# Spreading DMA issue over the sync and scalar queues in the mode-load, mode-mixing and projection phases, with all mixing PSUM evacuation moved to the vector engine

A Trainium2 kernel in raw Bass, reviewed for correctness before it was run.

## The reference

~~~python
import numpy as np
import jax
import jax.numpy as jnp
def _softmax(x, axis=-1):
    return jax.nn.softmax(x, axis=axis)
def _gelu(x):
    return jax.nn.gelu(x, approximate=True)
def _silu(x):
    return jax.nn.silu(x)
def _sigmoid(x):
    return jax.nn.sigmoid(x)
def _layernorm(x, axis=-1, eps=1e-5):
    m = jnp.mean(x, axis=axis, keepdims=True)
    v = jnp.var(x, axis=axis, keepdims=True)
    return (x - m) / jnp.sqrt(v + eps)
def _scatter_add(tgt, idx, src, axis=0):
    return tgt.at[idx].add(src)
def _segment_sum(src, seg, n):
    return jax.ops.segment_sum(src, seg, n)
kernel_name = 'mk_conv_preact_d2_conv_nhwc64_85dc10'
def setup_inputs(seed: int = 0):
    np.random.seed(seed)
    _w = jnp.asarray
    def _rec_inputs():
        import jax
        import jax.numpy as jnp
        _gk = jax.random.key(seed)
        x = -0.000125 + 0.9999 * jax.random.normal(jax.random.fold_in(_gk, 1), (8, 256, 256, 64), jnp.float32)
        return x
    x = _rec_inputs()
    def _L0_conv_setup():
        import jax, jax.numpy as jnp
        import numpy as np
        MODES = 16
        DIMS = 2
        WIDTH = 64
        key = jax.random.key(seed)
        k1, k2, k3, k4 = jax.random.split(key, 4)
        scale = 1.0 / (np.sqrt(2.0) * WIDTH * WIDTH)
        bound = np.sqrt(1.0 / WIDTH)
        x = jax.random.normal(k1, (8, 256, 256, WIDTH), dtype=jnp.float32)
        conv = scale * jax.random.normal(k2, (2, MODES, MODES, WIDTH, WIDTH), dtype=jnp.float32)
        skip_kernel = jax.random.uniform(k3, (WIDTH, WIDTH), minval=-bound, maxval=bound, dtype=jnp.float32)
        skip_bias = jax.random.uniform(k4, (WIDTH,), minval=-bound, maxval=bound, dtype=jnp.float32)
        return {'x': x, 'conv': conv, 'skip_kernel': skip_kernel, 'skip_bias': skip_bias}
    _L0_conv_all = _L0_conv_setup()
    _L0_conv_in = {k: v for k, v in _L0_conv_all.items() if k in ('conv', 'skip_kernel', 'skip_bias', )}
    del _L0_conv_all
    def _L1_conv_setup():
        import jax, jax.numpy as jnp
        import numpy as np
        def _complex_matmul_2d(a, w):
            wr, wi = (w[..., 0], w[..., 1])
            ar, ai = (jnp.real(a), jnp.imag(a))
            out_r = jnp.einsum('bixy,ioxy->boxy', ar, wr) - jnp.einsum('bixy,ioxy->boxy', ai, wi)
            out_i = jnp.einsum('bixy,ioxy->boxy', ai, wr) + jnp.einsum('bixy,ioxy->boxy', ar, wi)
            return out_r + 1j * out_i
        key = jax.random.key(seed)
        ks = jax.random.split(key, 5)
        B, M, N, C, NM = (16, 256, 256, 64, 32)
        x = jax.random.normal(ks[0], (B, M, N, C), dtype=jnp.float32)
        fw_scale = 1.0 / (C * C) ** 0.5 * 0.5
        fw1 = jax.random.normal(ks[1], (C, C, NM, NM, 2), dtype=jnp.float32) * fw_scale
        fw2 = jax.random.normal(ks[2], (C, C, NM, NM, 2), dtype=jnp.float32) * fw_scale
        W = jax.random.normal(ks[3], (C, C), dtype=jnp.float32) * (1.0 / C ** 0.5)
        b = jnp.zeros((C,), dtype=jnp.float32)
        return {'x': x, 'fw1': fw1, 'fw2': fw2, 'W': W, 'b': b}
    _L1_conv_all = _L1_conv_setup()
    _L1_conv_in = {k: v for k, v in _L1_conv_all.items() if k in ('fw1', 'fw2', 'W', 'b', )}
    del _L1_conv_all
    return {
        "x": x,
        "L0_conv_conv": _L0_conv_in["conv"],
        "L0_conv_skip_kernel": _L0_conv_in["skip_kernel"],
        "L0_conv_skip_bias": _L0_conv_in["skip_bias"],
        "L1_conv_fw1": _L1_conv_in["fw1"],
        "L1_conv_fw2": _L1_conv_in["fw2"],
        "L1_conv_W": _L1_conv_in["W"],
        "L1_conv_b": _L1_conv_in["b"],
    }
def reference(x, L0_conv_conv, L0_conv_skip_kernel, L0_conv_skip_bias, L1_conv_fw1, L1_conv_fw2, L1_conv_W, L1_conv_b):
    import jax
    import jax.numpy as jnp
    def _L0_conv_ref(x, conv, skip_kernel, skip_bias):
        import jax, jax.numpy as jnp
        import numpy as np
        MODES = 16
        DIMS = 2
        WIDTH = 64
        spatial = x.shape[-DIMS - 1:-1]
        w = conv[0] + 1j * conv[1]
        x_ft = jnp.fft.rfftn(x, axes=(-3, -2))
        x_ft_trunc = x_ft[..., :MODES, :MODES, :]
        out_trunc = jnp.einsum('bxyi,xyio->bxyo', x_ft_trunc, w)
        out_ft = jnp.zeros(x_ft.shape[:-1] + (WIDTH,), dtype=x_ft.dtype)
        out_ft = out_ft.at[..., :MODES, :MODES, :].set(out_trunc)
        spectral = jnp.fft.irfftn(out_ft, s=spatial, axes=(-3, -2))
        skip = x @ skip_kernel + skip_bias
        return spectral + skip
    def _L1_conv_ref(x, fw1, fw2, W, b):
        import jax, jax.numpy as jnp
        import numpy as np
        def _complex_matmul_2d(a, w):
            wr, wi = (w[..., 0], w[..., 1])
            ar, ai = (jnp.real(a), jnp.imag(a))
            out_r = jnp.einsum('bixy,ioxy->boxy', ar, wr) - jnp.einsum('bixy,ioxy->boxy', ai, wi)
            out_i = jnp.einsum('bixy,ioxy->boxy', ai, wr) + jnp.einsum('bixy,ioxy->boxy', ar, wi)
            return out_r + 1j * out_i
        B, M, N, C = x.shape
        nm = fw1.shape[2]
        O = fw1.shape[1]
        xt = jnp.transpose(x, (0, 3, 1, 2))
        scale_fwd = jnp.sqrt(jnp.asarray(M * N, dtype=jnp.float32))
        x_ft = jnp.fft.rfft2(xt, s=(M, N)) / scale_fwd
        a = x_ft[:, :, :nm, :nm]
        blk1 = _complex_matmul_2d(a, fw1)
        blk2 = _complex_matmul_2d(a, fw2)
        out_ft = jnp.zeros((B, O, N, M // 2 + 1), dtype=x_ft.dtype)
        out_ft = out_ft.at[:, :, :nm, :nm].set(blk1)
        out_ft = out_ft.at[:, :, N - nm:, :nm].set(blk2)
        out = jnp.fft.irfft2(out_ft, s=(N, M))
        scale_bwd = jnp.sqrt(jnp.asarray(N * (M // 2 + 1), dtype=jnp.float32))
        out = out / scale_bwd
        out = jnp.transpose(out, (0, 2, 3, 1))
        res = out @ W + b
        return jax.nn.relu(res + out)
    def _gn(v, G=32, eps=1e-5):
        B_, H_, W_, C_ = v.shape
        g = v.reshape(B_, H_, W_, G, C_ // G)
        m = jnp.mean(g, axis=(1, 2, 4), keepdims=True)
        s = jnp.var(g, axis=(1, 2, 4), keepdims=True)
        return ((g - m) / jnp.sqrt(s + eps)).reshape(v.shape)
    def _ln_c(v, eps=1e-6):
        m = jnp.mean(v, axis=-1, keepdims=True)
        s = jnp.var(v, axis=-1, keepdims=True)
        return (v - m) / jnp.sqrt(s + eps)
    def _ln_t(v, eps=1e-5):
        m = jnp.mean(v, axis=-1, keepdims=True)
        s = jnp.var(v, axis=-1, keepdims=True)
        return (v - m) / jnp.sqrt(s + eps)
    def _to_tokens(v):
        B_, H_, W_, C_ = v.shape
        return v.reshape(B_, H_ * W_, C_)
    def _from_tokens(t, like):
        return t.reshape(like.shape)
    x = x + _L0_conv_ref(_gn(x), L0_conv_conv, L0_conv_skip_kernel, L0_conv_skip_bias)
    x = x + _L1_conv_ref(_gn(x), L1_conv_fw1, L1_conv_fw2, L1_conv_W, L1_conv_b)
    return x
_drawn_inputs = setup_inputs
def setup_inputs(seed=0):
    import zlib
    import numpy as np
    out = dict(_drawn_inputs(seed))
    spreads = {'L1_conv_b': (0.0, 0.1)}
    factors = {'L0_conv_conv': 200.0, 'L1_conv_fw1': 200.0, 'L1_conv_fw2': 200.0, 'L1_conv_W': 200.0}
    for name, (base, spread) in spreads.items():
        noise = np.random.default_rng([zlib.crc32(name.encode()), seed]).standard_normal(out[name].shape)
        drawn = base * np.exp(spread * noise) if base else spread * noise
        out[name] = jnp.asarray(drawn.astype(out[name].dtype))
    for name, factor in factors.items():
        out[name] = (out[name] * factor).astype(out[name].dtype)
    return out
~~~

## The kernel before

This version passed the check below.

Parts that the change does not touch are left out, as marked.

~~~python
from contextlib import ExitStack
import numpy as np
import concourse.bass as bass
from concourse import mybir
F32 = mybir.dt.float32
F16 = mybir.dt.float16
ALU = mybir.AluOpType
ACT = mybir.ActivationFunctionType
AX = mybir.AxisListType
N = 256
C = 64
P = 128
HALVES = N // P
K0 = 16
K1 = 32
EPS = 1e-5
CW = 16
QUADS = 4
ROW_W = 8
TURN_C = 4
KC = 4
OH = C // 2
class Memory:
    def __init__(self, nc):
        self.nc, self.stack = nc, ExitStack()
    def sb(self, name, shape, dt=F32):
        return self.stack.enter_context(self.nc.sbuf_tensor(name, shape, dt))
    def ps(self, name, shape, dt=F32):
        return self.stack.enter_context(self.nc.psum_tensor(name, shape, dt))
    def sem(self, name):
        return self.stack.enter_context(self.nc.semaphore(name))
# ... lines 32 to 35 left out
def load_constants(nc, pairs):
    with Memory(nc) as m:
        landed = m.sem("constants_landed")
        with nc.Block() as block:
            @block.sync
            def _(sp):
                for dst, src in pairs:
                    sp.dma_start(dst, src).then_inc(landed, 16)
                sp.wait_ge(landed, 16 * len(pairs))
def pass_1(nc, B, x, modes_x, gram, rows_dft, cols_dft, eye):
    with Memory(nc) as m:
# ... lines 47 to 68 left out
        STEPS = P // CW
        HALF_STEPS = 2 * STEPS
        TURN_STEPS = C // (2 * TURN_C)
        KP = K1 // 2
        KP_STEP = KP // (HALF_STEPS - TURN_STEPS)
        def images(eng, image):
            image(0, 0, False, False)
            with eng.Fori(0, (B - 2) // 2) as n:
# ... lines 77 to 80 left out
        def _(sp):
            with sp.Fori(0, B) as b:
                for t in range(STEPS):
                    for i in range(QUADS):
                        hh, blk = divmod(i, 2)
                        sp.wait_ge(low, (b * STEPS + t) * QUADS + i + 1)
                        sp.dma_start(
                            stage[t % 2][i][:, :, :],
                            x[bass.ds(b, 1), hh * P:(hh + 1) * P, blk * P + t * CW:blk * P + (t + 1) * CW, :]
                            .rearrange("o h w c -> h (o w) c")).then_inc(landed[t % 2][i], 16)
        def next_step(b, t):
            return (b, t + 1) if t + 1 < STEPS else (b + 1, 0)
        @block.scalar
        def _(act):
            def split(b, t, i):
                act.wait_ge(landed[t % 2][i], 16 * (b * (STEPS // 2) + t // 2 + 1))
                if i == 0:
                    act.wait_ge(parts_used, b * STEPS + t + 1)
                nc.scalar.activation(parts[t % 2][:, i, :, 0:C], stage[t % 2][i][:, :, :], ACT.Copy).then_inc(high, 1)
            def take_rows(b, parity, t, lag):
                act.wait_ge(rows_ready, 2 * (b * STEPS + t) + 1)
# ... lines 102 to 104 left out
                nc.scalar.activation(rows[parity][:, :, j:j + ROW_W], row_ps[0][:, :, :].rearrange("p w c -> p c w"),
                                     ACT.Copy).then_inc(rows_taken[0], 1)
            def take_turn(b, s):
                act.wait_ge(turn_ready, ((b + 1) * TURN_STEPS + s) * 2 + 1)
# ... lines 109 to 111 left out
                nc.scalar.activation(turned[:, :, c:c + TURN_C], turn_ps[0][:, :, :].rearrange("p c n -> p n c"),
                                     ACT.Copy).then_inc(turn_taken[0], 1)
            def take_modes(b):
                act.wait_ge(modes_ready, 2 * b + 2)
# ... lines 116 to 219 left out
        def _(pe):
# ... lines 221 to 290 left out
            for s in range(HALF_STEPS - TURN_STEPS):
                columns(B - 1, s)
def fw_slot(weights, f):
    return weights[f * C:(f + 1) * C, :, :, :].rearrange("i o x y -> i o (x y)")
def fw_chunk(fw, at, part):
    return fw.rearrange("i o x y r -> i o (x y r)")[:, part * OH:(part + 1) * OH, at:at + KC * 2 * K1]
def norm_0(nc, B, gram, apply, modes_x, planes_d, x1_modes, fw, fw_first, w):
    MODES = K0 * K0
    MC = 64
    MB = 32
    XB = 8
    xm = x1_modes
    with Memory(nc) as m:
        products = m.sb("products", [P, B, C])
# ... lines 305 to 311 left out
        A = m.sb("A", [P, B, C])
        const = m.sb("const", [C, B])
        mixed_in = m.sb("mixed_in", [P, MODES, 2, B])
        weights = [fw_first[:, :, :, :].rearrange("p o x y -> p (o x y)")[:, i * MC * C:(i + 1) * MC * C]
                   .rearrange("p (m o) -> p m o", o=C) for i in range(2)]
        S = m.sb("S", [C, 2, K0, B, K0])
        S_weighted = m.sb("S_weighted", [C, 2, K0, B, K0])
        S_real = m.sb("S_real", [C, 2, K0, B, K0])
        cross_sum = m.sb("cross_sum", [C, B])
        planes = [m.sb(f"planes{i}", [B * K0, XB, C]) for i in range(2)]
        xm_parts = [m.sb(f"xm_parts{i}", [C, 2, 512], F16) for i in range(2)]
        plane_parts = m.sb("plane_parts", [B * K0, 3, 2, K0, C], F16)
        zeros = m.sb("zeros", [B * (K1 - K0), (ROWS - COS_0) * C], F16)
        ps_products = m.ps("ps_products", [P, 512])
        ps_small = m.ps("ps_small", [P, 512])
        ps_mix = [m.ps(f"ps_mix{i}", [P, 512]) for i in range(2)]
        ps_apply = [m.ps(f"ps_apply{i}", [P, 512]) for i in range(2)]
        ps_plane = [m.ps(f"ps_plane{i}", [P, XB, C]) for i in range(2)]
        modes_landed = m.sem("modes_landed")
        fw_landed = m.sem("fw_first_landed")
        weights_landed = [m.sem(f"weights_landed{i}") for i in range(2)]
# ... lines 333 to 363 left out
        BANKS = MODES // MB
        PIECES = 4 * B
        def piece(t):
            b, q = divmod(t, 4)
            return xm[0:C, b, :, :, :].rearrange("c x r y -> c (x r y)")[:, q * 512:(q + 1) * 512]
        def pieces_of(bank):
            return range(bank * PIECES // BANKS, (bank + 1) * PIECES // BANKS)
        def plane_slots(t):
            plane, q = divmod(t, K0 // XB)
            return [plane_parts[:, plane, part, q * XB:(q + 1) * XB, :] for part in range(2)]
        @block.sync
        def _(sp):
            for b in range(B):
                sp.dma_start(xm[0:C, b, :, :, :], modes_x[b]).then_inc(modes_landed, 16)
                sp.dma_start(xm[C:, b, 0:K0, :, :], modes_x[b, :, 0:K0]).then_inc(modes_landed, 16)
            for k in range(MODES // MC):
                if k >= 2:
                    sp.wait_ge(mix_ready, (k - 1) * MC // MB)
                for r in range(2):
                    sp.dma_start(
                        weights[k % 2][r * C:(r + 1) * C, :, :],
                        w["conv"][r].rearrange("x y i o -> i (x y) o")[:, k * MC:(k + 1) * MC, :],
                    ).then_inc(weights_landed[k % 2], 16)
            sp.wait_ge(mix_ready, BANKS)
            for f in range(2):
                sp.dma_start(fw_slot(fw_first, f), fw_chunk(fw[f], 0, 0)).then_inc(fw_landed, 16)
            for g in range(2):
                for first, row, plane in ((0, COS_0, g), (1, SIN_0, g + 1)):
                    sp.wait_ge(plane_split, 2 * (plane + 1))
                    for part in range(2):
                        sp.dma_start(planes_d[:, part, g, 0:K0, row:row + K0 - first, :].rearrange("b y k c -> b y (k c)"),
                                     plane_parts[:, plane, part, first:, :].rearrange("p k c -> p (k c)"),
                                     ).then_inc(planes_stored, 16)
            for b in range(B):
                sp.wait_ge(x1_ready[b % 2], b // 2 + 1)
                sp.dma_start(xm[C:2 * C, b, :, :, :], xm[0:C, b, :, :, :]).then_inc(x1_copied, 16)
            sp.wait_ge(x1_copied, 16 * B)
            sp.wait_ge(planes_stored, 16 * 8)
            sp.wait_ge(fw_landed, 32)
        @block.gpsimd
        def _(pool):
# ... lines 405 to 408 left out
            pool.wait_ge(zeroed, 3)
            for part in range(2):
                for g in range(2):
                    pool.dma_start(planes_d[:, part, g, K0:K1, COS_0:ROWS, :].rearrange("b y k c -> b y (k c)"),
                                   zeros[:, :]).then_inc(zeros_stored, 16)
            for t in range(6):
                pool.wait_ge(plane_taken, 2 * (t + 1))
                high, low = plane_slots(t)
                nc.gpsimd.tensor_tensor(low, planes[t % 2][:, :, :], high, ALU.subtract).then_inc(plane_split, 1)
            pool.wait_ge(zeros_stored, 16 * 4)
        @block.scalar
        def _(act):
            for n in range(2):
                act.wait_ge(var_ready, n + 1)
                nc.scalar.activation(std[0:P >> n, :], var[0:P >> n, :], ACT.Sqrt).then_inc(std_ready, 1)
                if n == 1:
                    act.wait_ge(centered, 1)
                    for b in range(1, B, 2):
                        v = xm[0:C, b, :, :, :].rearrange("p x r y -> p (x r y)")
                        nc.scalar.activation(v, v, ACT.Copy, scale=rstd[0:C, b:b + 1]).then_inc(x1_ready[1], 1)
                    break
                def high(t):
                    nc.scalar.activation(xm_parts[t % 2][:, 0, :], piece(t), ACT.Copy, scale=1 / 16).then_inc(xm_high, 1)
                high(0)
                high(1)
                act.wait_ge(input_ready, 1)
                for t in range(PIECES):
                    act.wait_ge(U_ready, t + 1)
                    nc.scalar.activation(piece(t), ps_apply[t % 2][0:C, :], ACT.Copy).then_inc(U_taken, 1)
                    if t + 2 < PIECES:
                        high(t + 2)
                for t in range(6):
# ... lines 441 to 443 left out
                    for dst in (plane_slots(t)[0], planes[t % 2][:, :, :]):
                        nc.scalar.activation(dst, ps_plane[t % 2][0:B * K0, :, :], ACT.Copy).then_inc(plane_taken, 1)
        @block.vector
        def _(dve):
# ... lines 448 to 473 left out
            step(nc.vector.tensor_scalar(sums[:, 1, :], sums[:, 1, :], 1 / N / N, None, ALU.mult))
            dve.wait_ge(modes_landed, 32 * B)
            nc.vector.tensor_scalar(sums[:, 0, :], xm[:, :, 0, 0, 0], 1 / N, None, ALU.mult).then_inc(sums_ready, 1)
            norm(0, P)
            for b in range(B):
# ... lines 479 to 481 left out
            for b in range(B):
                for d in range(2):
                    rows = slice(d * C, (d + 1) * C)
                    for r in range(2):
                        src = xm[rows, b, 0:K0, r if d == 0 else 1 - r, 0:K0]
                        dst = mixed_in[rows, :, r, b].rearrange("p (x y) -> p x y", x=K0)
                        nc.vector.tensor_scalar(dst, src, rstd[rows, b:b + 1], -1.0 if (d, r) == (1, 0) else 1.0,
                                                ALU.mult, ALU.mult)
            dve.wait_ge(const_ready, 1)
            step(nc.vector.tensor_scalar(const[:, :], ps_small[0:C, 64:64 + B], w["skip_bias"][:, 0:1], float(N),
                                         ALU.add, ALU.mult))
            for d in range(2):
# ... lines 494 to 496 left out
                step(ins)
            dve.sem_inc(input_ready, 1)
            halves = [slice(0, C), slice(C, P)]
            for j, d in enumerate(halves):
# ... lines 501 to 509 left out
            for t in range(BANKS):
# ... lines 511 to 522 left out
                ins.then_inc(mix_taken, 1)
            dve.wait_ge(mix_taken, BANKS)
            step(nc.vector.tensor_tensor(S[:, 0, 0, :, 0], S[:, 0, 0, :, 0], const[:, :], ALU.add))
            dve.sem_inc(S_ready, 1)
# ... lines 527 to 548 left out
            step(nc.vector.tensor_tensor(cross_sum[:, :], cross_sum[:, :], ps_small[0:C, 128:128 + B], ALU.add))
            nc.vector.tensor_scalar(sums[0:C, 0, :], xm[0:C, :, 0, 0, 0], 1 / N, None, ALU.mult).then_inc(sums_ready, 1)
            nc.vector.tensor_scalar(sums[0:C, 1, :], cross_sum[:, :], 1 / N / N, None, ALU.mult).then_inc(sums_ready, 1)
            norm(1, C)
            nc.vector.scalar_tensor_tensor(out=xm[0:C, :, 0, 0, 0], in0=means[0:C, 0, :], scalar=float(-N),
                                           in1=xm[0:C, :, 0, 0, 0], op0=ALU.mult, op1=ALU.add).then_inc(centered, 1)
            dve.wait_ge(centered, 1)
            for b in range(0, B, 2):
# ... lines 557 to 559 left out
        def _(pe):
# ... lines 561 to 586 left out
            pe.wait_ge(input_ready, 1)
            for t in range(BANKS):
                k = t * MB // MC
                if t * MB % MC == 0:
# ... lines 591 to 593 left out
                for j in range(MB):
                    mode = t * MB + j
                    last = nc.tensor.matmul(ps_mix[t % 2][0:C, j * 2 * B:(j + 1) * 2 * B],
                                            weights[k % 2][:, mode % MC, :],
                                            mixed_in[:, mode, :, :].rearrange("p r b -> p (r b)"),
                                            start=True, stop=True)
# ... lines 600 to 611 left out
            for t in range(6):
                plane, q = divmod(t, K0 // XB)
                if t >= 2:
                    pe.wait_ge(plane_taken, 2 * (t - 1))
                r, eye = ((0, "eye"), (1, "eye"), (0, "minus_eye"))[plane]
                for x in range(XB):
                    last = nc.tensor.matmul(ps_plane[t % 2][0:B * K0, x, :],
                                            S[:, r, q * XB + x, :, :].rearrange("c b y -> c (b y)"), w[eye][0:C, 0:C],
                                            start=True, stop=True)
# ... lines 621 to 624 left out
def mixing_1(nc, B, x1_modes, fw, fw_first, mixed):
    SL = 2
    MG = K1 // 4
    R = 2 * 2 * B
    PASSES = C // OH
    CHUNK_STEPS = PASSES * KC
    BANKS = 4
    TURN = 8
    with Memory(nc) as m:
        weights = [fw_first] + [m.sb(f"fw{i}", [P, OH, KC, 2 * K1]) for i in range(1, SL)]
        blocks = [m.sb(f"blocks{i}", [P, 2, B, 2, K1]) for i in range(KC)]
        out = [m.sb(f"mix_out{i}", [P, MG, KC, 2 * C]) for i in range(2)]
        zeros = m.sb("mix_zeros", [2 * B, K1 // 2 * 2 * C])
        ps = [m.ps(f"mix_ps{i}", [P, MG, 2 * OH]) for i in range(BANKS)]
        landed = [m.sem(f"fw_landed{i}") for i in range(SL)]
        zeroed = m.sem("zeroed")
        zeros_stored = m.sem("mix_zeros_stored")
        placed = m.sem("placed")
        ready = m.sem("mix1_ready")
        taken_even = m.sem("mix1_taken_even")
        taken_odd = m.sem("mix1_taken_odd")
        stored_0 = [m.sem(f"mix1_stored_0{i}") for i in range(2)]
        stored_1 = [m.sem(f"mix1_stored_1{i}") for i in range(2)]
        block = m.stack.enter_context(nc.Block())
        CHUNKS_1 = K1 // KC
        LOADS = CHUNKS_1 * PASSES
        @block.sync
        def _(sp):
            def load(n):
                chunk, part = divmod(n, PASSES)
                if n >= SL:
                    sp.wait_ge(ready, (n - SL + 1) * KC)
                for f in range(2):
                    sp.dma_start(fw_slot(weights[n % SL], f), fw_chunk(fw[f], chunk * KC * 2 * K1, part)
                                 ).then_inc(landed[n % SL], 16)
            def store(chunk):
                sp.wait_ge(taken_even, ((chunk + 1) * CHUNK_STEPS + BANKS) // 2)
                sp.wait_ge(taken_odd, ((chunk + 1) * CHUNK_STEPS + BANKS) // 2)
                k, q = divmod(chunk * KC, TURN)
                for j in range(4):
                    sp.dma_start(mixed[0, :, :, k, j * MG:(j + 1) * MG, q:q + KC, :].rearrange("b r y q w -> (b r) y (q w)"),
                                 out[chunk % 2][32 * j:32 * j + R // 2, :, :, :].rearrange("p y q w -> p y (q w)"),
                                 ).then_inc(stored_0[chunk % 2], 16)
            sp.sem_inc(landed[0], 32)
            for n in range(1, SL):
                load(n)
            for chunk in range(CHUNKS_1):
                for n in range(chunk * PASSES + SL, (chunk + 1) * PASSES + SL):
                    if n < LOADS:
                        load(n)
                store(chunk)
            for i in range(2):
                sp.wait_ge(stored_0[i], 64 * (CHUNKS_1 // 2) + 1)
        @block.gpsimd
        def _(pool):
            for i in range(KC):
                nc.gpsimd.memset(blocks[i][:, :, :, :, :], 0.0).then_inc(zeroed, 1)
            nc.gpsimd.memset(zeros[:, :], 0.0).then_inc(zeroed, 1)
            pool.wait_ge(zeroed, KC + 1)
            for f, x in ((0, K1 // TURN), (1, 0)):
                for y in (0, K1 // 2):
                    pool.dma_start(mixed[f, :, :, x, y:y + K1 // 2, 0, :].rearrange("b r y w -> (b r) y w"),
                                   zeros[:, :].rearrange("p (y w) -> p y w", w=2 * C)).then_inc(zeros_stored, 16)
            for x in range(K1):
                if x >= KC:
                    pool.wait_ge(ready, x // KC * CHUNK_STEPS - KC + x % KC + 1)
                for f in range(2):
                    rows = slice(f * C, (f + 1) * C)
                    nc.gpsimd.tensor_copy(blocks[x % KC][rows, f, :, :, :].rearrange("p b r y -> p b (r y)"),
                                          x1_modes[rows, :, x, :, :].rearrange("p b r y -> p b (r y)")).then_inc(placed, 1)
            pool.wait_ge(zeros_stored, 64)
        @block.tensor
        def _(pe):
            with pe.Fori(0, K1 // TURN) as t:
                for i in range(TURN // KC):
                    for part in range(PASSES):
                        n = i * PASSES + part
                        pe.wait_ge(landed[n % SL], 32 * (t * (TURN // KC * PASSES // SL) + n // SL + 1))
                        for k in range(KC):
                            step = n * KC + k
                            if part == 0:
                                pe.wait_ge(placed, 2 * (t * TURN + i * KC + k + 1))
                            pe.wait_ge((taken_even, taken_odd)[k % 2], t * (TURN * PASSES // 2) + step // 2 + 1)
                            for g in range(MG):
                                for j in range(4):
                                    y = MG * j + g
                                    last = nc.tensor.matmul(
                                        ps[step % BANKS][32 * j:32 * j + R, g, :],
                                        blocks[k][:, :, :, :, y].rearrange("p f b r -> p (f b r)"),
                                        weights[n % SL][:, :, k, 2 * y:2 * y + 2],
                                        start=True, stop=True, tile_position=(0, 32 * j))
                            last.then_inc(ready, 1)
        def quadrants():
            return [slice(32 * j, 32 * j + R) for j in range(4)] if R < 32 else [slice(0, P)]
        @block.scalar
        def _(act):
            act.sem_inc(taken_even, BANKS // 2)
            for i in range(2):
                act.sem_inc(stored_0[i], 1)
            with act.Fori(0, K1 // TURN) as t:
                for i in range(TURN // KC):
                    act.wait_ge(stored_0[i], 64 * t + 1)
                    act.wait_ge(stored_1[i], 64 * KC * t + 1)
                    for part in range(PASSES):
                        for k in range(KC):
                            step = (i * PASSES + part) * KC + k
                            if k % 2 == 0:
                                act.wait_ge(ready, t * (TURN * PASSES) + step + 1)
                                for rows in quadrants():
                                    last = nc.scalar.activation(out[i][rows, :, k, part * 2 * OH:(part + 1) * 2 * OH],
                                                                ps[step % BANKS][rows, :, :], ACT.Copy)
                                last.then_inc(taken_even, 1)
                            if part < PASSES - 1:
                                continue
                            act.wait_ge((taken_even, taken_odd)[k % 2],
                                        t * (TURN * PASSES // 2) + step // 2 + 1 + BANKS // 2)
                            x = i * KC + k
                            at, q = K1 // TURN - (x > 0) - t, -x % TURN
                            for j in range(4):
                                act.dma_start(
                                    mixed[1].rearrange("b r x y q w -> (b r) x y q w")
                                    [:, bass.ds(at, 1), j * MG:(j + 1) * MG, q, :].rearrange("p o y w -> p (o y) w"),
                                    out[i][32 * j + R // 2:32 * j + R, :, k, :]).then_inc(stored_1[i], 16)
            for i in range(2):
                act.wait_ge(stored_1[i], 64 * KC * (K1 // TURN) + 1)
        @block.vector
        def _(dve):
            dve.sem_inc(taken_odd, BANKS // 2)
            for i in range(2):
                dve.sem_inc(stored_1[i], 1)
            with dve.Fori(0, K1 // TURN) as t:
                for i in range(TURN // KC):
                    dve.wait_ge(stored_0[i], 64 * t + 1)
                    dve.wait_ge(stored_1[i], 64 * KC * t + 1)
                    for part in range(PASSES):
                        for k in range(1, KC, 2):
                            step = (i * PASSES + part) * KC + k
                            dve.wait_ge(ready, t * (TURN * PASSES) + step + 1)
                            for rows in quadrants():
                                last = nc.vector.tensor_copy(out[i][rows, :, k, part * 2 * OH:(part + 1) * 2 * OH],
                                                             ps[step % BANKS][rows, :, :])
                            last.then_inc(taken_odd, 1)
PROJECT_SCALE = 1.0 / (N * float(np.sqrt(np.float32(N * (N // 2 + 1)))))
def project_1(nc, B, mixed, planes_d, w):
    Q = K1 // 4 + 1
    STEP = 3
    STEPS = 2 * Q // STEP
    LOADS = 4
    STORES = 11
    with Memory(nc) as m:
        raw = [m.sb(f"raw{i}", [P, 2, 2, Q, C, 2]) for i in range(2)]
        T = [m.sb(f"T{f}", [P, Q, 2, C]) for f in range(2)]
        GH = [m.sb(f"GH{i}", [P, Q, 2, 2, C]) for i in range(2)]
        turned = [m.sb(f"turned{i}", [P, STEP, P]) for i in range(2)]
        out = [m.sb(f"project_out{i}", [P, 2, 2, 2, Q, C], F16) for i in range(2)]
        ps_turn = [m.ps(f"ps_turn{i}", [P, STEP, P]) for i in range(2)]
        ps_out = [m.ps(f"ps_out{i}", [P, STEP, 2, C]) for i in range(4)]
        cleared = m.sem("raw_cleared")
        landed = [m.sem(f"raw_landed{i}") for i in range(2)]
        combined = m.sem("combined")
        summed = m.sem("summed")
        turn_ready = m.sem("turn_ready")
        turn_taken = m.sem("turn_taken")
        out_ready = m.sem("out_ready")
        out_high = m.sem("out_high")
        out_taken = m.sem("out_taken")
        stored = [m.sem(f"planes_stored{i}") for i in range(2)]
        block = m.stack.enter_context(nc.Block())
        def out_slots(b, s):
            h, q = divmod(s * STEP, Q)
            return [out[b % 2][:, h, part, :, q:q + STEP, :] for part in range(2)]
        @block.sync
        def _(sp):
            def load(b):
                v = raw[b % 2]
                for f in range(2):
                    src = mixed[f, b].rearrange("r x y q w -> (x y) r (q w)")
                    sp.dma_start(v[:, f, :, 0:Q - 1, :, :].rearrange("p r k o w -> p r (k o w)"),
                                 src[0:P]).then_inc(landed[b % 2], 16)
                    sp.dma_start(v[0:K1, f, :, Q - 1, :, :].rearrange("p r o w -> p r (o w)"),
                                 src[P:, :, 0:2 * C]).then_inc(landed[b % 2], 16)
            for b in range(min(B, 2)):
                sp.wait_ge(cleared, b + 1)
                load(b)
            for b in range(B):
                if b + 2 < B:
                    sp.wait_ge(combined, 4 * (b + 1))
                    load(b + 2)
                sp.wait_ge(out_taken, (b + 1) * STEPS)
                v = out[b % 2]
                dst = planes_d[b].rearrange("q g y k c -> y (q g) (k c)")
                PX = (Q - 1) * C
                G, H = (v[:, h, :, :, :, :].rearrange("p q g k c -> p (q g) (k c)") for h in range(2))
                stores = [
                    (dst[:, :, K1 * C:SIN_1 * C], G[0:K1, :, PX:]),
                    (dst[:, :, SIN_1 * C:SIN_1 * C + PX - C], H[0:K1, :, C:PX]),
                    (dst[:, :, (ROWS_1 - 1) * C:ROWS_1 * C], H[0:K1, :, PX:])]
                for g in range(4):
                    stores.append((dst[:, g, 0:4 * PX].rearrange("y (x k) -> x y k", x=4), G[:, g, 0:PX]))
                    stores.append((dst[:, g, SIN_1 * C + PX - C:SIN_1 * C + 4 * PX - C]
                                   .rearrange("y (x k) -> x y k", x=3), H[K1:, g, 0:PX]))
                for rows, src in stores:
                    sp.dma_start(rows, src).then_inc(stored[b % 2], 16)
            for i in range(min(B, 2)):
                sp.wait_ge(stored[i], 16 * STORES * ((B - i + 1) // 2))
        @block.vector
        def _(dve):
            def combine(b):
                dve.wait_ge(landed[b % 2], 16 * LOADS * (b // 2 + 1))
                v = raw[b % 2]
                if b >= 1:
                    dve.wait_ge(summed, 2 * b)
                for f in range(2):
                    nc.vector.tensor_tensor(T[f][:, :, 0, :], v[:, f, 0, :, :, 0], v[:, f, 1, :, :, 1],
                                            ALU.subtract).then_inc(combined, 1)
                    nc.vector.tensor_tensor(T[f][:, :, 1, :], v[:, f, 0, :, :, 1], v[:, f, 1, :, :, 0],
                                            ALU.add).then_inc(combined, 1)
            def add_up(b):
                dve.wait_ge(combined, 4 * (b + 1))
                if b >= 2:
                    dve.wait_ge(turn_ready, (b - 1) * STEPS)
# ... lines 846 to 849 left out
            for i in range(2):
                nc.vector.memset(raw[i][:, :, :, Q - 1, :, :].rearrange("p f r o w -> p (f r) (o w)"),
                                 0.0).then_inc(cleared, 1)
            dve.wait_ge(cleared, 2)
            combine(0)
            add_up(0)
            for b in range(B):
                for s in range(STEPS):
# ... lines 858 to 864 left out
                    last.then_inc(out_taken, 1)
                    if s == 0 and b + 1 < B:
                        combine(b + 1)
                    if s == 1 and b + 1 < B:
                        add_up(b + 1)
        @block.tensor
        def _(pe):
            def turn(n):
                b, s = divmod(n, STEPS)
                if s == 0:
                    pe.wait_ge(summed, 2 * (b + 1))
                if n >= 2:
                    pe.wait_ge(turn_taken, n - 1)
                for j in range(STEP):
                    h, q = divmod(s * STEP + j, Q)
                    last = nc.tensor.transpose(ps_turn[n % 2][:, j, :],
                                               GH[b % 2][:, q, h, :, :].rearrange("p r c -> p (r c)"), w["eye"][:, :])
                last.then_inc(turn_ready, 1)
            turn(0)
            for n in range(B * STEPS):
# ... lines 885 to 889 left out
                for j in range(STEP):
                    h = (n % STEPS * STEP + j) // Q
                    first = n % STEPS == 0 and j == 0
                    last = nc.tensor.matmul(ps_out[n % 4][:, j, :, :].rearrange("p a c -> p (a c)"),
                                            turned[n % 2][:, j, :], w["project"][:, h, :], start=True, stop=not first)
# ... lines 895 to 899 left out
        def _(act):
            def take_turn(n):
                act.wait_ge(turn_ready, n + 1)
                if n >= 2:
                    act.wait_ge(out_ready, n - 1)
                nc.scalar.activation(turned[n % 2][:, :, :], ps_turn[n % 2][:, :, :], ACT.Copy).then_inc(turn_taken, 1)
            take_turn(0)
            for n in range(B * STEPS):
                b, s = divmod(n, STEPS)
                if n + 1 < B * STEPS:
                    take_turn(n + 1)
                if b >= 2 and s == 0:
                    act.wait_ge(stored[b % 2], 16 * STORES * (b // 2))
                act.wait_ge(out_ready, n + 1)
                nc.scalar.activation(out_slots(b, s)[0], ps_out[n % 4][:, :, :, :].rearrange("p j g c -> p g j c"),
                                     ACT.Copy, scale=PROJECT_SCALE).then_inc(out_high, 1)
COS_1, SIN_1 = 0, K1 + 1
ROWS_1 = 2 * K1 + 1
COS_0, SIN_0 = ROWS_1, ROWS_1 + K0
ROWS = ROWS_1 + 2 * K0 - 1
AGAIN = ROWS
R0 = ROWS - ROWS_1
TILE_0 = 3 * R0 - 1
WB = 128
BLOCKS = N // WB
COPIES = 6
EVEN = 16
W2 = 32
UW = 8
UNITS = W2 // UW
CHUNKS = HALVES * N // W2
U = CHUNKS * UNITS
UB = U // BLOCKS
X_SLOTS = 4
Y_SLOTS = 4
GC = 4
GROUPS_2 = C // GC
LAST_TABLES = ("eye", "waves_w", "waves_h1", "waves_h0")
TURN_GROUPS = 2
PARTS_2 = GROUPS_2 // TURN_GROUPS
TILE_SHAPE = [P, WB // UW, C, UW]
def pass_2(nc, B, x, y, apply, planes, w):
    with Memory(nc) as m:
        D = m.sb("planes_in", [P, ROWS, C], F16)
# ... lines 944 to 950 left out
        y_out = [m.sb(f"y_out{i}", [P, W2, C]) for i in range(Y_SLOTS)]
        ps_col = [m.ps(f"ps_col{i}", [P, WB // UW, GC, UW]) for i in range(2)]
        ps_turn = [m.ps(f"ps_xt{i}", [P, UW // 2, P]) for i in range(2)]
        ps_y = [m.ps(f"ps_y{i}", [P, C, UW]) for i in range(2)]
        ps_wave = [m.ps(f"ps_wave{i}", [P, C, UW]) for i in range(2)]
        planes_landed = m.sem("planes_landed")
        planes_turned = m.sem("planes_turned")
# ... lines 958 to 973 left out
        def group_of(u):
            t, g = divmod(u, UB)
            return (t == 1, 1 - t, g) if g < GROUPS_2 else None
        def group_number(b, t, g):
            return (b * BLOCKS + t) * GROUPS_2 + g
        @block.sync
        def _(sp):
            def load(b, ch):
                wq, hh = chunk_at(ch)
                sp.wait_ge(turn_ready, (b * CHUNKS + ch + 1) * UNITS)
                sp.dma_start(x_in[ch % X_SLOTS][:, :, :],
                             x[bass.ds(b, 1), hh * P:(hh + 1) * P, wq * W2:(wq + 1) * W2, :]
                             .rearrange("o h w c -> h (o w) c")).then_inc(x_landed[ch % X_SLOTS], 16)
            def load_planes(b):
                v = planes[bass.ds(b, 1)].rearrange("o q g y k c -> (o q g y) k c")
                sp.wait_ge(planes_turned, PARTS_2 * b + 1)
                sp.dma_start(D[:, :, :], v).then_inc(planes_landed, 16)
            def fill_tiles(b, t):
                sp.wait_ge(col_taken, group_number(b, t, GROUPS_2 - 1) + 3)
                high, low, zero = high_tile[t], low_tile[t], tile_0[t]
                for dst, src in ((low[AGAIN:], high[SIN_1:ROWS_1]),
# ... lines 995 to 998 left out
                                 (zero[2 * R0:], high[COS_0 + 1:ROWS])):
                    sp.dma_start(dst, src).then_inc(tiles_filled, 16)
            def image(b, last):
                for ch in range(CHUNKS):
# ... lines 1003 to 1034 left out
        def _(pool):
            pool.wait_ge(planes_turned, 1)
            for b in range(B):
# ... lines 1038 to 1040 left out
                for n in range(PARTS_2):
# ... lines 1042 to 1044 left out
                    nc.gpsimd.tensor_copy(by_channel[:, part, 0:ROWS],
                                          D[:, :, part].rearrange("p k c -> p c k")).then_inc(planes_turned, 1)
        @block.scalar
        def _(act):
            def columns(b, t, g):
                act.wait_ge(col_ready, group_number(b, t, g) + 1)
                nc.scalar.activation(columns_of(high_tile[t], g), column_bank(g), ACT.Copy, scale=1 / 16).then_inc(col_high, 1)
            def split(b, u):
                act.wait_ge(turn_ready, b * U + u + 1 + X_SLOTS * UNITS)
                act.wait_ge(y_ready, b * U + u + 1)
                nc.scalar.activation(turned[u % 2][:, 0, :, :], ps_turn[u % 2][:, :, :], ACT.Copy).then_inc(turn_high, 1)
            def image(b, last):
                for u in range(U):
# ... lines 1058 to 1236 left out
def two_fourier_layers(nc, x, conv, skip_kernel, skip_bias, fw1, fw2, W, bias, y, tables):
    B = x.shape[0]
    scratch = {}
    for name, shape, dt in (("modes_x", (B, C, K1, 2, K1), F32), ("planes", (B, 2, 2, K1, ROWS, C), F16),
                            ("mixed", (2, B, 2, K1 // 8 + 1, K1, 8, 2 * C), F32)):
        scratch[name] = nc.dram_tensor(name, shape, dt, kind="Internal").ap()
# ... lines 1243 to 1272 left out
def kernel(x, L0_conv_conv, L0_conv_skip_kernel, L0_conv_skip_bias, L1_conv_fw1, L1_conv_fw2, L1_conv_W, L1_conv_b):
# ... lines 1274 to 1279 left out
    def take(name, a, kind="ExternalInput"):
        a = np.ascontiguousarray(a)
        arrays[name] = a
        return nc.dram_tensor(name, a.shape, mybir.dt.from_np(a.dtype), kind=kind).ap()
    args = [take(f"in_{name}", a) for name, a in given.items()]
    tables = {name: take(f"table_{name}", a) for name, a in dft_constants().items()}
    y = nc.dram_tensor("out_y", np.shape(x), F32, kind="ExternalOutput").ap()
# ... lines 1287 to 1289 left out
~~~

## The change

The change shares DMA issue between the sync and scalar sequencers, so that neither holds up the loads and stores of a phase. In `norm_0` the scalar queue loads the upper copy of the modes. In `mixing_1` it loads the second filter's weights and stores `mixed[1]`, while the vector engine alone empties the PSUM banks and counts them in one semaphore, `taken`. In `project_1` the scalar queue prefetches image `b + 2` into `raw`, so the sync queue is left with the first two loads and the plane stores.

~~~diff
--- before.py
+++ after.py
@@ -374,9 +374,8 @@
         @block.sync
         def _(sp):
             for b in range(B):
                 sp.dma_start(xm[0:C, b, :, :, :], modes_x[b]).then_inc(modes_landed, 16)
-                sp.dma_start(xm[C:, b, 0:K0, :, :], modes_x[b, :, 0:K0]).then_inc(modes_landed, 16)
             for k in range(MODES // MC):
                 if k >= 2:
                     sp.wait_ge(mix_ready, (k - 1) * MC // MB)
                 for r in range(2):
@@ -417,8 +416,10 @@
                 nc.gpsimd.tensor_tensor(low, planes[t % 2][:, :, :], high, ALU.subtract).then_inc(plane_split, 1)
             pool.wait_ge(zeros_stored, 16 * 4)
         @block.scalar
         def _(act):
+            for b in range(B):
+                act.dma_start(xm[C:, b, 0:K0, :, :], modes_x[b, :, 0:K0]).then_inc(modes_landed, 16)
             for n in range(2):
                 act.wait_ge(var_ready, n + 1)
                 nc.scalar.activation(std[0:P >> n, :], var[0:P >> n, :], ACT.Sqrt).then_inc(std_ready, 1)
                 if n == 1:
@@ -640,42 +641,58 @@
         zeroed = m.sem("zeroed")
         zeros_stored = m.sem("mix_zeros_stored")
         placed = m.sem("placed")
         ready = m.sem("mix1_ready")
-        taken_even = m.sem("mix1_taken_even")
-        taken_odd = m.sem("mix1_taken_odd")
+        taken = m.sem("mix1_taken")
         stored_0 = [m.sem(f"mix1_stored_0{i}") for i in range(2)]
         stored_1 = [m.sem(f"mix1_stored_1{i}") for i in range(2)]
         block = m.stack.enter_context(nc.Block())
         CHUNKS_1 = K1 // KC
         LOADS = CHUNKS_1 * PASSES
+        def load(eng, f, n):
+            chunk, part = divmod(n, PASSES)
+            if n >= SL:
+                eng.wait_ge(ready, (n - SL + 1) * KC)
+            eng.dma_start(fw_slot(weights[n % SL], f), fw_chunk(fw[f], chunk * KC * 2 * K1, part)
+                          ).then_inc(landed[n % SL], 16)
         @block.sync
         def _(sp):
-            def load(n):
-                chunk, part = divmod(n, PASSES)
-                if n >= SL:
-                    sp.wait_ge(ready, (n - SL + 1) * KC)
-                for f in range(2):
-                    sp.dma_start(fw_slot(weights[n % SL], f), fw_chunk(fw[f], chunk * KC * 2 * K1, part)
-                                 ).then_inc(landed[n % SL], 16)
             def store(chunk):
-                sp.wait_ge(taken_even, ((chunk + 1) * CHUNK_STEPS + BANKS) // 2)
-                sp.wait_ge(taken_odd, ((chunk + 1) * CHUNK_STEPS + BANKS) // 2)
+                sp.wait_ge(taken, (chunk + 1) * CHUNK_STEPS + BANKS)
                 k, q = divmod(chunk * KC, TURN)
                 for j in range(4):
                     sp.dma_start(mixed[0, :, :, k, j * MG:(j + 1) * MG, q:q + KC, :].rearrange("b r y q w -> (b r) y (q w)"),
                                  out[chunk % 2][32 * j:32 * j + R // 2, :, :, :].rearrange("p y q w -> p y (q w)"),
                                  ).then_inc(stored_0[chunk % 2], 16)
             sp.sem_inc(landed[0], 32)
             for n in range(1, SL):
-                load(n)
+                load(sp, 0, n)
             for chunk in range(CHUNKS_1):
                 for n in range(chunk * PASSES + SL, (chunk + 1) * PASSES + SL):
                     if n < LOADS:
-                        load(n)
+                        load(sp, 0, n)
                 store(chunk)
             for i in range(2):
                 sp.wait_ge(stored_0[i], 64 * (CHUNKS_1 // 2) + 1)
+        @block.scalar
+        def _(act):
+            def store(chunk):
+                act.wait_ge(taken, (chunk + 1) * CHUNK_STEPS + BANKS)
+                for k in range(KC):
+                    t, x = divmod(chunk * KC + k, TURN)
+                    at, q = K1 // TURN - (x > 0) - t, -x % TURN
+                    for j in range(4):
+                        act.dma_start(mixed[1, :, :, at, j * MG:(j + 1) * MG, q, :].rearrange("b r y w -> (b r) y w"),
+                                      out[chunk % 2][32 * j + R // 2:32 * j + R, :, k, :]).then_inc(stored_1[chunk % 2], 16)
+            for n in range(1, SL):
+                load(act, 1, n)
+            for chunk in range(CHUNKS_1):
+                for n in range(chunk * PASSES + SL, (chunk + 1) * PASSES + SL):
+                    if n < LOADS:
+                        load(act, 1, n)
+                store(chunk)
+            for i in range(2):
+                act.wait_ge(stored_1[i], 64 * KC * (CHUNKS_1 // 2) + 1)
         @block.gpsimd
         def _(pool):
             for i in range(KC):
                 nc.gpsimd.memset(blocks[i][:, :, :, :, :], 0.0).then_inc(zeroed, 1)
@@ -703,9 +720,9 @@
                         for k in range(KC):
                             step = n * KC + k
                             if part == 0:
                                 pe.wait_ge(placed, 2 * (t * TURN + i * KC + k + 1))
-                            pe.wait_ge((taken_even, taken_odd)[k % 2], t * (TURN * PASSES // 2) + step // 2 + 1)
+                            pe.wait_ge(taken, t * (TURN * PASSES) + step + 1)
                             for g in range(MG):
                                 for j in range(4):
                                     y = MG * j + g
                                     last = nc.tensor.matmul(
@@ -715,56 +732,26 @@
                                         start=True, stop=True, tile_position=(0, 32 * j))
                             last.then_inc(ready, 1)
         def quadrants():
             return [slice(32 * j, 32 * j + R) for j in range(4)] if R < 32 else [slice(0, P)]
-        @block.scalar
-        def _(act):
-            act.sem_inc(taken_even, BANKS // 2)
-            for i in range(2):
-                act.sem_inc(stored_0[i], 1)
-            with act.Fori(0, K1 // TURN) as t:
-                for i in range(TURN // KC):
-                    act.wait_ge(stored_0[i], 64 * t + 1)
-                    act.wait_ge(stored_1[i], 64 * KC * t + 1)
-                    for part in range(PASSES):
-                        for k in range(KC):
-                            step = (i * PASSES + part) * KC + k
-                            if k % 2 == 0:
-                                act.wait_ge(ready, t * (TURN * PASSES) + step + 1)
-                                for rows in quadrants():
-                                    last = nc.scalar.activation(out[i][rows, :, k, part * 2 * OH:(part + 1) * 2 * OH],
-                                                                ps[step % BANKS][rows, :, :], ACT.Copy)
-                                last.then_inc(taken_even, 1)
-                            if part < PASSES - 1:
-                                continue
-                            act.wait_ge((taken_even, taken_odd)[k % 2],
-                                        t * (TURN * PASSES // 2) + step // 2 + 1 + BANKS // 2)
-                            x = i * KC + k
-                            at, q = K1 // TURN - (x > 0) - t, -x % TURN
-                            for j in range(4):
-                                act.dma_start(
-                                    mixed[1].rearrange("b r x y q w -> (b r) x y q w")
-                                    [:, bass.ds(at, 1), j * MG:(j + 1) * MG, q, :].rearrange("p o y w -> p (o y) w"),
-                                    out[i][32 * j + R // 2:32 * j + R, :, k, :]).then_inc(stored_1[i], 16)
-            for i in range(2):
-                act.wait_ge(stored_1[i], 64 * KC * (K1 // TURN) + 1)
         @block.vector
         def _(dve):
-            dve.sem_inc(taken_odd, BANKS // 2)
+            dve.sem_inc(taken, BANKS)
             for i in range(2):
+                dve.sem_inc(stored_0[i], 1)
                 dve.sem_inc(stored_1[i], 1)
             with dve.Fori(0, K1 // TURN) as t:
                 for i in range(TURN // KC):
                     dve.wait_ge(stored_0[i], 64 * t + 1)
                     dve.wait_ge(stored_1[i], 64 * KC * t + 1)
                     for part in range(PASSES):
-                        for k in range(1, KC, 2):
+                        for k in range(KC):
                             step = (i * PASSES + part) * KC + k
                             dve.wait_ge(ready, t * (TURN * PASSES) + step + 1)
                             for rows in quadrants():
                                 last = nc.vector.tensor_copy(out[i][rows, :, k, part * 2 * OH:(part + 1) * 2 * OH],
                                                              ps[step % BANKS][rows, :, :])
-                            last.then_inc(taken_odd, 1)
+                            last.then_inc(taken, 1)
 PROJECT_SCALE = 1.0 / (N * float(np.sqrt(np.float32(N * (N // 2 + 1)))))
 def project_1(nc, B, mixed, planes_d, w):
     Q = K1 // 4 + 1
     STEP = 3
@@ -792,25 +779,22 @@
         block = m.stack.enter_context(nc.Block())
         def out_slots(b, s):
             h, q = divmod(s * STEP, Q)
             return [out[b % 2][:, h, part, :, q:q + STEP, :] for part in range(2)]
+        def load(eng, b):
+            v = raw[b % 2]
+            for f in range(2):
+                src = mixed[f, b].rearrange("r x y q w -> (x y) r (q w)")
+                eng.dma_start(v[:, f, :, 0:Q - 1, :, :].rearrange("p r k o w -> p r (k o w)"),
+                              src[0:P]).then_inc(landed[b % 2], 16)
+                eng.dma_start(v[0:K1, f, :, Q - 1, :, :].rearrange("p r o w -> p r (o w)"),
+                              src[P:, :, 0:2 * C]).then_inc(landed[b % 2], 16)
         @block.sync
         def _(sp):
-            def load(b):
-                v = raw[b % 2]
-                for f in range(2):
-                    src = mixed[f, b].rearrange("r x y q w -> (x y) r (q w)")
-                    sp.dma_start(v[:, f, :, 0:Q - 1, :, :].rearrange("p r k o w -> p r (k o w)"),
-                                 src[0:P]).then_inc(landed[b % 2], 16)
-                    sp.dma_start(v[0:K1, f, :, Q - 1, :, :].rearrange("p r o w -> p r (o w)"),
-                                 src[P:, :, 0:2 * C]).then_inc(landed[b % 2], 16)
             for b in range(min(B, 2)):
                 sp.wait_ge(cleared, b + 1)
-                load(b)
+                load(sp, b)
             for b in range(B):
-                if b + 2 < B:
-                    sp.wait_ge(combined, 4 * (b + 1))
-                    load(b + 2)
                 sp.wait_ge(out_taken, (b + 1) * STEPS)
                 v = out[b % 2]
                 dst = planes_d[b].rearrange("q g y k c -> y (q g) (k c)")
                 PX = (Q - 1) * C
@@ -909,8 +893,11 @@
                 if n + 1 < B * STEPS:
                     take_turn(n + 1)
                 if b >= 2 and s == 0:
                     act.wait_ge(stored[b % 2], 16 * STORES * (b // 2))
+                if s == 1 and b + 2 < B:
+                    act.wait_ge(combined, 4 * (b + 1))
+                    load(act, b + 2)
                 act.wait_ge(out_ready, n + 1)
                 nc.scalar.activation(out_slots(b, s)[0], ps_out[n % 4][:, :, :, :].rearrange("p j g c -> p g j c"),
                                      ACT.Copy, scale=PROJECT_SCALE).then_inc(out_high, 1)
 COS_1, SIN_1 = 0, K1 + 1
~~~

## The check

The check is the build for the chip, then a run in the instruction-level simulator with its race detector on. The run must end, and the outputs must be finite and agree with the reference within bounds. The ways it can end:

A. it passes
B. a data race: two accesses to the same memory (SBUF, PSUM or DRAM) that nothing orders, a PSUM bank conflict among them
C. a semaphore race: a wait that different increments can meet, or an increment or clear that is not ordered with a wait and can change what the wait sees
D. deadlock or hang: instructions wait on each other for ever, whether the build finds the cycle, the simulator stops, or the run times out
E. NaN or inf turns up in an output or on the way
F. wrong values: finite, but they differ from the reference by more than the check allows
G. a read of memory that was never written or still holds another tile's data, or an access out of bounds
H. the build refuses the kernel: no space, an operand or instruction that the hardware rules do not allow, or a check of the builder such as low-precision accumulation
I. the chip stops the program with an error

## The review, before the run

The riskiest point is semaphores that two DMA queues now increment, so those come first.

**`landed` in `mixing_1`.** SP loads `f = 0` and ACT loads `f = 1`, 16 each, so one load `n` still adds 32.
- PE waits for `32 * (2t + n // 2 + 1)`, since `TURN // KC * PASSES // SL` is 2.
- A mixed count would need one queue to run two loads ahead on the same slot. Load 3 waits for `ready >= (3 - 2 + 1) * 4 = 8`, so PE has finished load 1 and passed `landed[1] >= 32`.
- Load 2 waits for `ready >= 4`, which follows PE's wait on `sp.sem_inc(landed[0], 32)`. Both queues execute the same `eng.wait_ge(ready, ...)`.
- That wait also orders the overwrite of `weights[n % SL]` after its last matmul.

**`taken`.** DVE adds `BANKS` = 4 first, then 1 per step over 64 steps.
- PE step s waits for s + 1, so step s - 4 has left bank s % 4. With 16 steps per trip, `t * (TURN * PASSES) + step + 1` is right.
- Both stores wait for `(chunk + 1) * 8 + 4`, which is every evacuation of the chunk.
- DVE is the only incrementer and completes in order. ScalarE no longer touches these banks.

**`out` reuse.** DVE waits for `stored_0[i] >= 64t + 1` and `stored_1[i] >= 256t + 1`.
- A chunk adds 4 × 16 = 64 from SP and 4 × 4 × 16 = 256 from ACT, and DVE's `sem_inc` supplies the 1 in both.
- The final waits are 257 on SP and 1025 on ACT, and each is reached exactly.
- Chunk 2t + i cannot add early, because its stores need `taken` from evacuations behind this wait.

**Deadlock in `mixing_1`.** On both queues, chunk c issues loads 2c + 2 and 2c + 3, which need `ready` up to 8c + 8, and then its store.
- Those matmuls use loads 2c and 2c + 1, issued one iteration earlier.
- Their evacuations need at most the store of chunk c - 2, also issued earlier. No cycle closes.

**Store addresses.** `divmod(chunk * KC + k, TURN)` gives the same t and x as the old loop's t and `i * KC + k`.
- x = 0 writes `at` 4..1 with q = 0. x > 0 writes `at` 3..0 with q = 7..1.
- Pool zeroes the one remaining slot of `mixed[1]`, (0, 0), so nothing overlaps.
- Source and destination are both [16, 8, 128] for B = 8, where R = 32.

**`project_1`.** ACT runs `act.wait_ge(combined, 4 * (b + 1))` before `load(act, b + 2)`, so all four reads of `raw[b % 2]` are complete.
- `combine(b)` has passed its `landed` wait by then, so counts 64, 128, ... cannot mix between SP's first loads and ACT's later ones.
- Deadlock: DVE calls `combine(b + 1)` after evacuating (b, 0). That needs ACT's output at (b, 0), which follows ACT's load at (b - 1, 1). ACT's own wait needs `combine(b)`, done by DVE at (b - 1, 0).
- STEPS is 6, so the `s == 1` branch occurs for every image. SP's stores no longer sit behind a load.
- The cleared `Q - 1` column is ordered by `cleared` and then `combined`.

**`norm_0`.** `modes_landed` still totals 16 × 2B, and the visible wait is the full `32 * B`.
- ACT reads `xm` only after `var_ready`, which DVE reaches after that wait.
- Reading `modes_x` from SP relies on the block boundary ordering all engines. The earlier version relied on the same: ACT stored `mixed[1]` in `mixing_1` and SP read it in `project_1`.

**Checked and safe, in brief.**
- The evacuation shape [128, 8, 64] matches its `out` slice.
- An fp32 copy on DVE gives the same values as ACT Copy, so the numerics do not move.
- No new SBUF or PSUM space is used, and one semaphore fewer.
- The hoisted `load` helpers use only names defined before them.
- ACT already issued DMAs of this kind.

**Least trust:** `landed` in `mixing_1`, fed by two queues. It closes through `ready`. The omitted lines of `norm_0` could hold a partial wait on `modes_landed`, but such a wait would already have been unsound with unordered DMA completions.

Chances: A 0.91, B 0.02, C 0.025, D 0.015, E 0.002, F 0.01, G 0.005, H 0.01, I 0.003.

Forecast: A

## The result

The version passed the check. It also gave the right result on a Trainium2 chip.

## Why

The change passed the check and also gave the right result on a Trainium2 chip. No separate run isolates one part of it, so the ordering below is read from the code. Every broken variant described here was not run.

**Weights fed by two queues (`landed` in `mixing_1`).** SP and ACT each add 16 per load, and PE waits for whole loads with `32 * (t * (TURN // KC * PASSES // SL) + n // SL + 1)`. The danger is one queue running ahead, so that 16 from load 1 and 16 from load 3 on the same side meet `landed[1] >= 32`. The shared helper prevents this with `eng.wait_ge(ready, (n - SL + 1) * KC)`. For load 3 that is `ready >= 8`, which PE reaches only after it has passed the wait for both halves of load 1. The same wait keeps new weights out of a slot until its last matmul. Without it on ACT alone, the two ACT halves could meet the count while SP's half was still in flight.

**PSUM banks and `taken`.** One engine now produces the whole count: `dve.sem_inc(taken, BANKS)`, then one per step. PE's step s waits for s + 1, so step s - 4 has left the bank that step s rewrites. Both stores wait for `(chunk + 1) * CHUNK_STEPS + BANKS`, which is 12 for chunk 0. Had `BANKS` been left out, the wait would be 8. That is met after four evacuations, when the second half of `out[0]` is still unwritten.

**Reuse of `out`.** DVE waits for both stores of a slot, at `64 * t + 1` and `64 * KC * t + 1`. SP adds 4 × 16 = 64 per chunk and ACT adds 4 × 4 × 16 = 256. The extra 1 in `stored_0` was given by ACT before and now comes from DVE, through the added `dve.sem_inc(stored_0[i], 1)`. The 1 in `stored_1` came from DVE already. Losing that line in the move would hang the kernel. DVE's wait on `stored_0[0]` precedes its first evacuation. SP's first store comes after a wait for `taken >= 12`, of which DVE would have given only 4.

**No cycle between loads and stores.** In chunk c each queue issues loads 2c + 2 and 2c + 3, then its store; the last chunk has no loads left and only stores. The loads need `ready` up to 8c + 8, whose matmuls use loads 2c and 2c + 1, issued earlier. Evacuating chunk c needs at most the stores of chunk c - 2, also issued earlier.

**Prefetch in `project_1`.** ACT issues `load(act, b + 2)` after `act.wait_ge(combined, 4 * (b + 1))`, so the four instructions of `combine(b)` that read `raw[b % 2]` are done. That wait cannot block for long. ACT has already taken a turned tile of image b, PE turned it only after `summed >= 2 * (b + 1)`, and `add_up(b)` opens with the same `combined` wait. A wait value two images later would close a cycle. ACT would stand before the load, while the awaited `combine(b + 2)` would need that load's `landed`.

**Mode loads in `norm_0`.** The total is unchanged at 32B and DVE's visible wait asks for all of it. ACT's first read of `xm` comes after `var_ready`, which follows that wait. The two queues write disjoint partitions.

**Not settled.** The result shows nothing about speed. Any other waits on `modes_landed`, and parts of `add_up`, lie in lines left out.

## On a chip

The output values of one simulated run show one timing of DMA completion. The Trainium skill, page "DMA: Bandwidth & Descriptors", says completions are not FIFO per issuing engine and that two in-flight DMAs on one semaphore can fill each other's count, so a wait for less than the full count could fail on a chip. The visible waits on the DMA semaphores that the change touches ask for full counts, and the one chip run reported gave the right result.

## The review in hindsight

The forecast was right. The step that decided it was working out `landed` with numbers: "Load 3 waits for `ready >= (3 - 2 + 1) * 4 = 8`, so PE has finished load 1 and passed `landed[1] >= 32`". That closes the place where two queues refill slots in turn on one semaphore. `landed` in `project_1` and `modes_landed` in `norm_0` are also fed by two queues, and the review treated each on its own. The check of the moved initial increments, "DVE's `sem_inc` supplies the 1 in both", closed the likeliest hang.

One statement was too broad: "Pool zeroes the one remaining slot of `mixed[1]`, (0, 0)". The x index has five values, and for x = 4 only q = 0 is written, so seven more slots there are never written. They do no harm because `project_1` reads those rows with `src[P:, :, 0:2 * C]`, which is q = 0 only. An uninitialised read should have been closed by that line.

The deadlock argument in `project_1` was sound. Its part about ACT's own wait could have been shorter: ACT's wait on `combined` is already implied by the turned tile it has taken.

## What to carry to other kernels

When one stream of DMAs is split over two queues that share a semaphore, check that neither queue can start its next load into a slot before the consumer has passed the full count of the last one and has finished reading the slot. When work moves between engines, list the initial `sem_inc` calls of the old engine and find each one again, and recompute every wait that counted them. For a load moved to another engine, place its wait and the consumer's wait in code order and look for a cycle.
